# A change to a kernel

A Trainium2 kernel in raw Bass. Each change is traced through the code before it is run; then its result is given, and at the end why.

## The inputs

From the reference program:

~~~python
kernel_name = 'mk_audio_tower_d1_tok_audfeat256_r4_5b3251'
~~~

The reference program's inputs, by name, type and shape:

~~~text
x: float32 [16, 256, 64]
L0_tok_w: float32 [5, 1, 64]
L0_tok_b: float32 [64]
L0_tok_gamma: float32 [64]
L0_tok_beta: float32 [64]
L0_tok_alpha: float32 [64]
L0_attn_rotations: float32 [1, 64, 4, 4]
L0_attn_norm1_g: float32 [64]
L0_attn_norm1_b: float32 [64]
L0_attn_q_w: float32 [64, 64]
L0_attn_kv_w: float32 [64, 128]
L0_attn_norm2_g: float32 [64]
L0_attn_norm2_b: float32 [64]
L0_attn_fc1_w: float32 [64, 256]
L0_attn_fc1_b: float32 [256]
L0_attn_fc2_w: float32 [256, 64]
L0_attn_fc2_b: float32 [64]
L0_ffn_Wr: float32 [64, 8]
L0_ffn_W1s: float32 [64, 256]
L0_ffn_b1s: float32 [256]
L0_ffn_W2s: float32 [256, 64]
L0_ffn_b2s: float32 [64]
L0_ffn_W1p: float32 [8, 64, 256]
L0_ffn_b1p: float32 [8, 256]
L0_ffn_W2p: float32 [8, 256, 64]
L0_ffn_b2p: float32 [8, 64]
~~~

## The kernel

This version passes the check below. Parts that the changes do not touch are left out, as marked.

~~~python
from contextlib import ExitStack
import numpy as np
import concourse.bass as bass
from concourse import mybir
F32 = mybir.dt.float32
F16 = mybir.dt.float16
U32 = mybir.dt.uint32
ALU = mybir.AluOpType
ACT = mybir.ActivationFunctionType
AX = mybir.AxisListType.X
P = 128
C = 64
E = 8
FF = 256
NB, T2 = 16, 256
T = T2 // 2
GN_EPS = 1e-3
LN_EPS = 1e-5
TAPS = 5
HASHES, BUCKETS, HEADS = 4, 8, 8
M = HASHES * BUCKETS
GB = 4
GROUPS = NB // GB
TOK = GB * T
PAIRS = E // 2
CHUNKS = 2 + 2 * E
STEPS = CHUNKS // 2
MASKED = float(2.0 ** 100)
TINY = 1e-30
FULL = 8192.0
STAGE_SLOTS = 18
STAGE_AT = (0, 10, 20, 30)
MOE_RATE = 2
STEP_SLOT = [2 * k + 3 for k in range(STEPS - 1)] + [CHUNKS]
Z_SLOT = [STEP_SLOT[2 + 2 * j] for j in range(PAIRS)]
MBC_SLOT = {4: (0, 1), 5: (2, 3)}
LAST = CHUNKS + 1
MOE_STRIDE = CHUNKS
def schedule():
    order, tick, turn = [], 0, 0
    turns = [[(g, turn - MOE_STRIDE * g) for g in range(GROUPS) if 0 <= turn - MOE_STRIDE * g <= LAST]
             for turn in range(MOE_STRIDE * (GROUPS - 1) + LAST + 1)]
    while turn < len(turns):
        stages = [(g, tick - STAGE_AT[g]) for g in range(GROUPS) if 0 <= tick - STAGE_AT[g] < STAGE_SLOTS]
        order += [("head", g, slot) for g, slot in stages]
        for k in range(MOE_RATE if stages or tick < STAGE_AT[-1] else 1):
            if turn < len(turns) and all(tick >= STAGE_AT[g] + STAGE_SLOTS for g, _ in turns[turn]):
                order += [("moe", g, slot) for g, slot in turns[turn]]
                turn += 1
            if k == 0:
                order += [("stage", g, slot) for g, slot in stages]
        tick += 1
    return order
ORDER = schedule()
def expert(n):
    return (n - 2) // 4 * 2 + (n - 2) % 2
def part(n):
    return (n - 2) // 2 % 2
def columns(sections):
    at, starts = 0, {}
    for name, width in sections:
        starts[name] = at
        at += width
    return starts, at
STEM, N_STEM = columns([("conv_w", TAPS * C), ("conv_b", C), ("gamma", C), ("beta", C), ("alpha", C), ("fc2_b", C)])
EARLY, N_EARLY = columns([
# ... lines 67 to 70 left out
LATE, N_LATE = columns([("w1s", FF), ("w1p", E * FF), ("fc2", 2 * C), ("w2s", 2 * C), ("w2p", E * 2 * C)])
def constants():
# ... lines 73 to 77 left out
    kcol = np.zeros((P, 1), np.float32)
    kcol[C], kcol[C + 1] = MASKED, -MASKED
    return {
        "ident": np.eye(P),
        "fold": np.tile(np.eye(C), (2, 1)),
        "hmask": hmask,
        "vmask": np.concatenate([p // M + 4 * h == chan // 8 for h in range(2)], 1),
        "pri": np.tile(8.0 - np.arange(BUCKETS), (P, 1)),
        "iota": np.tile(np.arange(E), (P, 1)),
# ... lines 87 to 89 left out
def build(nc, xp, stem_d, early_d, late_d, out):
    (WQ, WROT, WFC1, WR, W1S, W1P), NW = (0, 64, 96, 352, 360, 616), 616 + E * FF
    SEGS = [(WQ, C), (WROT, 32), (WFC1, FF), (WR, E), (W1S, FF), (W1P, E * FF)]
    HEAD = 4
    ctx = ExitStack()
    with ctx:
        def sb(name, shape, dt=F32):
            return ctx.enter_context(nc.sbuf_tensor(name, shape, dt))
        def ring(name, shape, dt=F32):
            pair = [sb(f"{name}{k}", shape, dt) for k in range(2)]
            return lambda g: pair[g % 2]
        stem = sb("stem", [P, N_STEM])
        early = sb("early", [P, N_EARLY])
        late = sb("late", [P, N_LATE])
        ident16 = sb("ident16", [P, P], F16)
        sel16 = sb("sel16", [16, PAIRS, P], F16)
# ... lines 106 to 110 left out
        y_all = sb("y_all", [P, NB, C])
        wall = sb("wall", [P, WR])
# ... lines 113 to 122 left out
        gb1 = sb("gb1", [C, C + 1])
        kaug = sb("kaug", [C + 2, C + 1])
        vaug = sb("vaug", [C + 2, C])
# ... lines 126 to 129 left out
        yc = ring("yc", [P, GB, C])
        ysq = ring("ysq", [P, GB, C])
        sqs = ring("sqs", [P, GB])
        gve = ring("gve", [P, GB])
# ... lines 134 to 157 left out
        vbd = ring("vbd", [P, GB, 2, P])
# ... lines 159 to 168 left out
        h2 = ring("h2", [P, GB, C])
        xf = ring("xf", [P, GB, C])
        xs3 = ring("xs3", [P, GB, 2, C], F16)
        xT3 = ring("xT3", [P, TOK], F16)
# ... lines 173 to 186 left out
        def bank(name, shape):
            return ctx.enter_context(nc.psum_tensor(name, shape, F32))
        H = bank("H", [P, 2, 512])
        Y = bank("Y", [P, 2, 512])
        S = bank("S", [P, 2, 512])
        Tb = bank("Tb", [P, 512])
        Ub = bank("Ub", [P, 512])
        U16 = Ub[:, :].bitcast(F16)
        names = """
            x_in0 x_in1 x_in2 x_in3 stem_in early_in late_in static pool_step prep_step
            gained gb1 misc_ps misc consts16 amax_head amax_rest wmax_head wmax_rest scale_head scale_rest
            hi_head hi_rest lo_head lo_rest conv0 conv_rest
            stage_step ysum mean yc ysq sqs var gve grstd vv1 rr1 xhat xh1 xl1 xt1_ps xT1 q_ps qT rot_ps
# ... lines 200 to 204 left out
        s = {n: ctx.enter_context(nc.semaphore(n)) for n in names}
        class Chain:
            def __init__(self, eng, sem):
                self.eng, self.sem, self.n = eng, sem, 0
            def link(self, ins):
                self.n += 1
                ins.then_inc(self.sem, 1)
                self.eng.wait_ge(self.sem, self.n)
        def bc(ap, axis, shape):
            return ap.unsqueeze(axis).to_broadcast(shape)
        def sec(name, n, rows=P):
            return early[0:rows, EARLY[name]:EARLY[name] + n]
        def stem_row(name):
            return bc(stem[:, STEM[name]:STEM[name] + C], 1, [P, GB, C])
        def seg_src(k):
            at, n = SEGS[k]
            if k < 3:
                return wall[:, at:at + n]
            return sec("wr", n) if k == 3 else late[:, LATE["w1s" if k == 4 else "w1p"]:][:, 0:n]
        def late_w(name, *dims):
            return late[:, LATE[name]:LATE[name] + int(np.prod(dims)) * C]
# ... lines 226 to 228 left out
        CW = stem[:, STEM["conv_w"]:STEM["conv_w"] + TAPS * C]
        stored = [s[f"stored{g}"] for g in range(GROUPS)]
        x_in = [s[f"x_in{g}"] for g in range(GROUPS)]
        XROW = xp.shape[1] * C
        block = ctx.enter_context(nc.Block())
        @block.sync
        def _(sp):
            for g in range(GROUPS):
                src = bass.AP(xp.tensor, g * GB * XROW, [[2 * C, P], [XROW, GB], [1, TAPS * C]])
                sp.dma_start(x_taps[:, g, :, :], src).then_inc(x_in[g], 16)
                if g == 0:
                    sp.dma_start(late[:, :], late_d).then_inc(s["late_in"], 16)
            for g in range(GROUPS):
                sp.wait_ge(s["ot"], g + 1)
                sp.dma_start(out[GB * g:GB * g + GB].rearrange("b t c -> t b c"), ot(g)[:, :, :]).then_inc(stored[g], 16)
            for g in range(GROUPS):
                sp.wait_ge(stored[g], 16)
        @block.gpsimd
        def _(pool):
# ... lines 248 to 252 left out
            pool.sem_inc(s["static"], 1)
            def conv_piece(g, k):
                if k == 0:
                    pool.wait_ge(s["stem_in"], 16)
                    pool.wait_ge(x_in[g], 16)
                if k < 5:
                    tap = slice(C * k, C * k + C)
                    chain.link(pool.tensor_tensor(prod[:, :, tap], x_taps[:, g, :, tap], bc(CW[:, tap], 1, [P, GB, C]), ALU.mult))
                elif k < 7:
                    a, b, n = ((0, 128, 128), (0, 64, 64))[k - 5]
                    chain.link(pool.tensor_tensor(prod[:, :, a:a + n], prod[:, :, a:a + n], prod[:, :, b:b + n], ALU.add))
                elif k == 7:
                    chain.link(pool.tensor_tensor(prod[:, :, 0:64], prod[:, :, 0:64], prod[:, :, 256:320], ALU.add))
                else:
                    ins = pool.tensor_tensor(y_all[:, GB * g:GB * g + GB, :], prod[:, :, 0:64], stem_row("conv_b"), ALU.add)
                    ins.then_inc(s["conv_rest"], 1)
                    pool.wait_ge(s["conv_rest"], g)
            def rsqrt(ready, out_ap, in_ap, exponent, done, g):
                pool.wait_ge(s[ready], g + 1)
                pool.tensor_tensor(out_ap, in_ap, exponent, ALU.pow).then_inc(s[done], 1)
            def split_low(xs, full, high, done, g):
                pool.wait_ge(s[high], g + 1)
                pool.tensor_tensor(xs[:, :, 1, :], full, xs[:, :, 0, :], ALU.subtract).then_inc(s[done], 1)
            def moe(g, slot):
                for j in range(PAIRS):
                    if slot == Z_SLOT[j]:
                        if j == 0:
                            pool.wait_ge(s["zsum_init"], g + 1)
                        else:
                            pool.wait_ge(s["zadd"], PAIRS * g + j)
                        pool.wait_ge(s["z"], PAIRS * g + j + 1)
                        pool.tensor_tensor(zsum(g)[:, :], zsum(g)[:, :], zt[:, j % 2, :], ALU.add).then_inc(s["zadd"], 1)
            def stage(g, slot):
                if slot == 3:
# ... lines 287 to 289 left out
                elif slot == 5:
                    split_low(xs1(g), xhat(g)[:, :, 0:C], "xh1", "xl1", g)
                elif slot == 6:
                    chain.link(pool.tensor_tensor(rb(g)[:, :, :], h1(g)[:, :, :], stem_row("fc2_b"), ALU.add))
                elif slot == 12:
                    rsqrt("vv2", rr2(g)[:, :], vv2(g)[:, :], nhalf[:, 0:GB], "rr2", g)
                elif slot == 13:
                    split_low(xs2(g), yhat(g)[:, :, :], "yh", "yl", g)
                elif slot == 14:
                    pool.tensor_tensor(rb(g)[:, :, :], rb(g)[:, :, :], r(g)[:, :, :], ALU.add).then_inc(s["rb"], 1)
                elif slot == 15:
                    rsqrt("vv3", rr3(g)[:, :], vv3(g)[:, :], nhalf[:, 0:GB], "rr3", g)
                elif slot == 16:
                    split_low(xs3(g), xf(g)[:, :, :], "xh3", "xl3", g)
            def maxima(lo, hi, ready, done):
                pool.wait_ge(s[ready], 1)
                pool.partition_all_reduce(w_max[:, lo:hi], w_amax[:, lo:hi], P, bass.bass_isa.ReduceOp.max).then_inc(s[done], 1)
            maxima(0, HEAD, "amax_head", "wmax_head")
            pieces = [(g, k) for g in range(1, GROUPS) for k in range(9)]
            for part_, g, slot in ORDER:
                if part_ == "head":
                    continue
                (moe if part_ == "moe" else stage)(g, slot)
                if part_ == "stage" and pieces:
                    conv_piece(*pieces.pop(0))
                    if g == 0 and slot < 3:
                        conv_piece(*pieces.pop(0))
                        conv_piece(*pieces.pop(0))
                if (part_, g, slot) == ("stage", 0, 8):
                    maxima(HEAD, 6, "amax_rest", "wmax_rest")
        @block.scalar
        def _(act):
            act.dma_start(stem[:, :], stem_d).then_inc(s["stem_in"], 16)
            act.dma_start(early[:, :], early_d).then_inc(s["early_in"], 16)
            def high_parts(lo, hi, scaled, done):
                act.wait_ge(s[scaled], 1)
                for k in range(lo, hi):
                    at, n = SEGS[k]
                    ins = act.activation(w_hi[:, at:at + n], seg_src(k), ACT.Copy, scale=w_scale[:, k:k + 1])
                ins.then_inc(s[done], 1)
            def copy(ready, out_ap, in_ap, done, g):
                act.wait_ge(s[ready], g + 1)
                act.activation(out_ap, in_ap, ACT.Copy).then_inc(s[done], 1)
            def moe(g, slot):
                if slot < CHUNKS:
                    n = CHUNKS * g + slot
                    act.wait_ge(s["mm1"], n + 1)
                    if n >= 4:
                        act.wait_ge(s["mm2"], (n - 4) // 2 + 1)
# ... lines 339 to 357 left out
            def stage(g, slot):
# ... lines 359 to 366 left out
                elif slot == 10:
                    act.wait_ge(s["ssub"], g + 1)
                    act.activation(sexp(g)[:, :, :], sexp(g)[:, :, :], ACT.Exp).then_inc(s["sexp"], 1)
                elif slot == 11:
                    copy("et_ps", eT(g)[:, :, :].rearrange("p a b -> p (a b)"), S[:, :, :].rearrange("p a b -> p (a b)"),
                         "eT", g)
                elif slot == 13:
                    copy("yhat", xs2(g)[:, :, 0, :], yhat(g)[:, :, :], "yh", g)
                elif slot == 16:
                    copy("xf", xs3(g)[:, :, 0, :], xf(g)[:, :, :], "xh3", g)
            def head(g, slot):
                if slot == 6:
                    copy("xt1_ps", xT1(g)[:, :], U16[:, 0:TOK], "xT1", g)
                elif slot == 7:
                    act.wait_ge(s["q_ps"], g + 1)
                    act.activation(qT(g)[0:C, :], S[0:C, 0, :], ACT.Identity, bias=bq[:, 0:1],
                                   scale=inv_q[0:C, 0:1]).then_inc(s["qT"], 1)
                elif slot == 14:
                    copy("xt2_ps", xT2(g)[:, :], U16[:, 0:TOK], "xT2", g)
                elif slot == 15:
                    for c in range(2):
                        act.wait_ge(s["fc1_ps"], 2 * g + c + 1)
                        act.activation(fg(g)[:, c, :], S[:, c, :], ACT.Gelu, bias=bfc1[:, c:c + 1],
                                       scale=w_inv[:, 2:3]).then_inc(s["fg"], 1)
                elif slot == 17:
                    if g >= 2:
                        act.wait_ge(s["mm1"], CHUNKS * (g - 1))
                    copy("xt3_ps", xT3(g)[:, :], U16[:, 0:TOK], "xT3", g)
            for part_, g, slot in ORDER:
                {"head": head, "stage": stage, "moe": moe}[part_](g, slot)
                if (part_, g, slot) == ("stage", 0, 1):
                    high_parts(0, HEAD, "scale_head", "hi_head")
                if (part_, g, slot) == ("stage", 0, 8):
                    high_parts(HEAD, 6, "scale_rest", "hi_rest")
        @block.vector
        def _(dve):
            prep = Chain(dve, s["prep_step"])
            chain = Chain(dve, s["stage_step"])
            mchain = Chain(dve, s["moe_step"])
            def maxima(lo, hi, done):
                for k in range(lo, hi):
                    ins = dve.tensor_reduce(w_amax[:, k:k + 1], seg_src(k), AX, ALU.max, apply_absolute_value=True)
                ins.then_inc(s[done], 1)
            def scales(lo, hi, ready, done):
                dve.wait_ge(s[ready], 1)
                prep.link(dve.tensor_scalar(w_some[:, lo:hi], w_max[:, lo:hi], TINY, None, ALU.max))
                prep.link(dve.tensor_scalar(w_pow[:, lo:hi].bitcast(U32), w_some[:, lo:hi].bitcast(U32), 0x7F800000, None,
                                            ALU.bitwise_and))
                prep.link(dve.tensor_scalar(w_inv[:, lo:hi], w_pow[:, lo:hi], 1.0 / FULL, None, ALU.mult))
                dve.reciprocal(w_scale[:, lo:hi], w_inv[:, lo:hi]).then_inc(s[done], 1)
                dve.wait_ge(s[done], 1)
            def low_parts(lo, hi, high, done):
                dve.wait_ge(s[high], 1)
                for k in range(lo, hi):
                    at, n = SEGS[k]
                    ins = dve.scalar_tensor_tensor(w_lo[:, at:at + n], seg_src(k), w_scale[:, k:k + 1],
                                                   w_hi[:, at:at + n], ALU.mult, ALU.subtract)
                ins.then_inc(s[done], 1)
            def conv_first():
                q = sexp(0)[:, :, :].rearrange("p a m -> p (a m)")
                q = q[:, 0:GB * TAPS * C - GB * C].rearrange("p (b n) -> p b n", b=GB)
                taps = x_taps[:, 0, :, :]
                y = y_all[:, 0:GB, :]
                dve.wait_ge(s["stem_in"], 16)
                dve.wait_ge(x_in[0], 16)
                dve.tensor_tensor(y, taps[:, :, 256:320], bc(CW[:, 256:320], 1, [P, GB, C]), ALU.mult)
                prep.link(dve.tensor_tensor(q, taps[:, :, 0:256], bc(CW[:, 0:256], 1, [P, GB, 4 * C]), ALU.mult))
                dve.tensor_tensor(q[:, :, 0:128], q[:, :, 0:128], q[:, :, 128:256], ALU.add)
                prep.link(dve.tensor_tensor(y, y, stem_row("conv_b"), ALU.add))
                prep.link(dve.tensor_tensor(q[:, :, 0:64], q[:, :, 0:64], q[:, :, 64:128], ALU.add))
                dve.tensor_tensor(y, y, q[:, :, 0:64], ALU.add).then_inc(s["conv0"], 1)
                dve.wait_ge(s["conv0"], 1)
            def stats(k, src, g):
                for b in range(GB):
                    ins = dve.bn_stats(st(g)[:, k, b, :], src[:, b, :])
                chain.link(ins)
                for b in range(GB):
                    ins = dve.bn_aggr(mv(g)[:, k, b, :], st(g)[:, k, b, :])
                chain.link(ins)
            def normalise(k, dst, src, rstd, g):
                for b in range(GB):
                    ins = dve.tensor_scalar(dst[:, b, 0:C], src[:, b, :], mv(g)[:, k, b, 0:1], rstd[:, b:b + 1],
                                            ALU.subtract, ALU.mult)
                return ins
            def moe(g, slot):
# ... lines 452 to 482 left out
                if slot == LAST:
# ... lines 484 to 486 left out
                    dve.tensor_tensor(ot(g)[:, :, :], Y[:, 1, 0:GB * C].rearrange("p (b c) -> p b c", b=GB), h2(g)[:, :, :],
                                      ALU.add).then_inc(s["ot"], 1)
            def stage(g, slot):
                y = y_all[:, GB * g:GB * g + GB, :]
                hashed = [P, GB * HASHES, BUCKETS]
                if slot == 0:
                    if g > 0:
                        dve.wait_ge(s["conv_rest"], g)
                    if g >= 2:
                        dve.wait_ge(s["xT3"], g - 1)
                    dve.tensor_reduce(ysum(g)[:, :], y, AX, ALU.add).then_inc(s["ysum"], 1)
                elif slot == 2:
                    dve.wait_ge(s["ysq"], g + 1)
                    dve.tensor_reduce(sqs(g)[:, :], ysq(g)[:, :, :], AX, ALU.add).then_inc(s["sqs"], 1)
                elif slot == 4:
                    dve.wait_ge(s["grstd"], g + 1)
                    for b in range(GB):
                        ins = dve.scalar_tensor_tensor(yc(g)[:, b, :], yc(g)[:, b, :], grstd(g)[:, b:b + 1],
# ... lines 505 to 534 left out
                elif slot == 9:
# ... lines 536 to 540 left out
                    dve.tensor_tensor(
                        vbd(g)[:, :, :, 0:C], Ub[:, P:P + GB * C].rearrange("p (b c) -> p b c", b=GB).unsqueeze(2).to_broadcast(
                            [P, GB, 2, C]),
                        sec("vmask", 2 * C).rearrange("p (k c) -> p k c", k=2).unsqueeze(1).to_broadcast(
                            [P, GB, 2, C]), ALU.mult).then_inc(s["kvbd"], 1)
                elif slot == 10:
                    dve.wait_ge(s["scores"], g + 1)
                    sc = S[:, :, :].rearrange("p a (b m) -> p (a b) m", m=M)
                    chain.link(dve.tensor_reduce(smax(g)[:, :], sc, AX, ALU.max))
                    dve.tensor_tensor(sexp(g)[:, :, :], sc, bc(smax(g)[:, :], 2, [P, GB * HEADS, M]), ALU.subtract).then_inc(
                        s["ssub"], 1)
                elif slot == 12:
                    dve.wait_ge(s["pv_ps"], g + 1)
                    pv = Tb[:, :].rearrange("p (b c) -> p b c", b=GB)
                    chain.link(dve.reciprocal(rden(g)[:, :, :], pv[:, :, C:2 * C:8]))
                    chain.link(dve.tensor_tensor(
                        r(g)[:, :, :].rearrange("p b (h d) -> p b h d", h=HEADS),
                        pv[:, :, 0:C].rearrange("p b (h d) -> p b h d", h=HEADS),
                        rden(g)[:, :, :].unsqueeze(3).to_broadcast([P, GB, HEADS, 8]), ALU.mult))
                    dve.tensor_tensor(r(g)[:, :, :], r(g)[:, :, :], xa(g)[:, :, :], ALU.add).then_inc(s["r"], 1)
                    dve.wait_ge(s["r"], g + 1)
                    stats(1, r(g), g)
                    dve.tensor_scalar(vv2(g)[:, :], mv(g)[:, 1, :, 1], LN_EPS, None, ALU.add).then_inc(s["vv2"], 1)
                elif slot == 13:
                    dve.wait_ge(s["rr2"], g + 1)
                    normalise(1, yhat(g), r(g), rr2(g), g).then_inc(s["yhat"], 1)
                elif slot == 15:
                    dve.wait_ge(s["fc2_ps"], g + 1)
                    dve.wait_ge(s["rb"], g + 1)
                    dve.tensor_tensor(h2(g)[:, :, :], Tb[:, 0:GB * C].rearrange("p (b c) -> p b c", b=GB), rb(g)[:, :, :],
                                      ALU.add).then_inc(s["h2"], 1)
                    dve.wait_ge(s["h2"], g + 1)
                    stats(2, h2(g), g)
                    dve.tensor_scalar(vv3(g)[:, :], mv(g)[:, 2, :, 1], LN_EPS, None, ALU.add).then_inc(s["vv3"], 1)
                elif slot == 16:
                    dve.wait_ge(s["rr3"], g + 1)
                    normalise(2, xf(g), h2(g), rr3(g), g).then_inc(s["xf"], 1)
            def head(g, slot):
                if slot == 1:
                    dve.wait_ge(s["mean"], g + 1)
                    dve.tensor_tensor(yc(g)[:, :, :], y_all[:, GB * g:GB * g + GB, :], bc(Ub[:, 0:GB], 2, [P, GB, C]),
                                      ALU.subtract).then_inc(s["yc"], 1)
                elif slot == 3:
                    dve.wait_ge(s["var"], g + 1)
                    dve.tensor_scalar(gve(g)[:, :], Tb[:, 0:GB], GN_EPS, None, ALU.add).then_inc(s["gve"], 1)
            conv_first()
            dve.wait_ge(s["early_in"], 16)
            dve.tensor_scalar(gb1[:, 0:C], sec("ident", C, C), sec("g1", 1, C), None, ALU.mult)
            dve.tensor_copy(gb1[:, C:C + 1], sec("b1", 1, C)).then_inc(s["gb1"], 1)
            wrot = wall[:, WROT:WROT + 32].rearrange("p (h k i) -> p h k i", h=HASHES, k=2)
            rot_in = sec("rot", 16).rearrange("p (h i) -> p h i", h=HASHES)
            dve.tensor_scalar(wall[:, WQ:WQ + C], sec("q", C), sec("g1", 1), None, ALU.mult)
            dve.tensor_scalar(wrot[:, :, 0, :], rot_in, sec("g1", 1), None, ALU.mult)
            dve.tensor_scalar(wrot[:, :, 1, :], rot_in, sec("g1", 1), -1.0, ALU.mult, ALU.mult)
            prep.link(dve.tensor_scalar(wall[:, WFC1:WFC1 + FF], sec("fc1", FF), sec("g2", 1), None, ALU.mult))
            maxima(0, HEAD, "amax_head")
            for part_, g, slot in ORDER:
                {"head": head, "stage": stage, "moe": moe}[part_](g, slot)
                if (part_, g) != ("stage", 0):
                    continue
                if slot == 0:
                    scales(0, HEAD, "wmax_head", "scale_head")
                    dve.tensor_scalar(inv_q[:, :], w_inv[:, 0:1], 8.0 ** -0.5, None, ALU.mult)
                    dve.tensor_scalar(inv_r[:, :], w_inv[:, 3:4], 0.5, None, ALU.mult)
                    dve.wait_ge(s["misc_ps"], 1)
                    dve.wait_ge(s["static"], 1)
                    misc = Y[:, 0, :]
                    dve.tensor_copy(kaug[0:C + 1, 0:C], misc[0:C + 1, 0:C])
                    dve.tensor_copy(kaug[C:C + 2, C:C + 1], early[C:C + 2, EARLY["kcol"]:EARLY["kcol"] + 1])
                    dve.tensor_copy(vaug[0:C + 1, :], misc[0:C + 1, C:2 * C])
                    dve.tensor_scalar(bq[:, :], misc[0:C, 128:129], 8.0 ** -0.5, None, ALU.mult)
                    for k, sign in enumerate((1.0, -1.0)):
                        dve.tensor_scalar(brot[:, :, :, k, :], misc[0:1, 130:146].rearrange("p (h i) -> p h i", h=HASHES)
                                          .unsqueeze(1).to_broadcast([1, GB, HASHES, 4]), w_scale[0:1, 1:2], sign,
                                          ALU.mult, ALU.mult)
                    dve.tensor_tensor(bfc1[:, :], misc[:, 146:148], sec("fc1_b", 2), ALU.add).then_inc(s["misc"], 1)
                if slot == 2:
                    dve.tensor_copy(sel16[:, :, :].rearrange("p j k -> p (j k)"), sec("sel", PAIRS * P, 16))
                    for k in range(2):
                        dve.tensor_copy(vbd(k)[:, :, :, C:2 * C], sec("vmask", 2 * C).rearrange("p (k c) -> p k c", k=2)
                                        .unsqueeze(1).to_broadcast([P, GB, 2, C]))
                    dve.tensor_copy(ident16[:, :], sec("ident", P)).then_inc(s["consts16"], 1)
                if slot == 3:
                    low_parts(0, HEAD, "hi_head", "lo_head")
                if slot == 4:
                    dve.wait_ge(s["late_in"], 16)
                    maxima(HEAD, 6, "amax_rest")
                if slot == 8:
                    scales(HEAD, 6, "wmax_rest", "scale_rest")
                if slot == 11:
                    low_parts(HEAD, 6, "hi_rest", "lo_rest")
        @block.tensor
        def _(pe):
            ident = sec("ident", P)
            held = {}
            def take(*banks):
                for b in banks:
                    if b in held:
                        pe.wait_ge(*held[b])
            def lend(b, sem, value):
                held[b] = (s[sem], value)
            def split_product(out_ap, at, n, rhs):
                pe.matmul(out_ap, w_hi[:, at:at + n], rhs, start=True, stop=False)
                return pe.matmul(out_ap, w_lo[:, at:at + n], rhs, start=False, stop=True)
            def transposes(xs, low, done, g):
                take("U")
                pe.wait_ge(s[low], g + 1)
                for b in range(GB):
                    ins = pe.transpose(U16[:, P * b:P * b + P], xs[:, b, :, :].rearrange("p k c -> p (k c)"), ident16[:, :])
                ins.then_inc(s[done], 1)
# ... lines 651 to 799 left out
                elif slot == 16:
                    transposes(xs3(g), "xl3", "xt3_ps", g)
                    lend("U", "xT3", g + 1)
            misc = Y[:, 0, :]
            pe.wait_ge(s["early_in"], 16)
            pe.wait_ge(s["gb1"], 1)
            pe.matmul(misc[0:C + 1, 0:2 * C], gb1[:, :], sec("kv", 2 * C, C), start=True, stop=True)
            pe.matmul(misc[0:C, 128:129], sec("q", C, C), sec("b1", 1, C), start=True, stop=True)
            pe.matmul(misc[0:1, 130:146], sec("b1", 1, C), sec("rot", 16, C), start=True, stop=True)
            for c in range(2):
                ins = pe.matmul(misc[:, 146 + c:147 + c], early[0:C, EARLY["fc1"] + P * c:EARLY["fc1"] + P * c + P],
                                sec("b2", 1, C), start=True, stop=True)
            ins.then_inc(s["misc_ps"], 1)
            pe.wait_ge(s["static"], 1)
            for part_, g, slot in ORDER:
                if (part_, g, slot) == ("stage", 0, 5):
                    pe.wait_ge(s["consts16"], 1)
                    pe.wait_ge(s["misc"], 1)
                    pe.wait_ge(s["lo_head"], 1)
                if (part_, g, slot) == ("moe", 0, 0):
                    pe.wait_ge(s["lo_rest"], 1)
                    pe.wait_ge(s["late_in"], 16)
                if part_ != "head":
                    (moe if part_ == "moe" else stage)(g, slot)
def lay_out(a):
    def both(w):
        return np.tile(w.reshape(C, -1), (2, 1))
    def everywhere(v):
        return np.tile(v.reshape(1, -1), (P, 1))
    def by_feature(w):
        return w.reshape(-1, P, C).transpose(1, 0, 2).reshape(P, -1)
    parts = {
        "conv_w": everywhere(a["L0_tok_w"]), "conv_b": everywhere(a["L0_tok_b"]), "gamma": everywhere(a["L0_tok_gamma"]),
        "beta": everywhere(a["L0_tok_beta"]), "alpha": everywhere(a["L0_tok_alpha"]), "fc2_b": everywhere(a["L0_attn_fc2_b"]),
        "b1p": a["L0_ffn_b1p"].reshape(-1, P).T, "b1s": a["L0_ffn_b1s"].reshape(-1, P).T,
        "fc1_b": a["L0_attn_fc1_b"].reshape(-1, P).T, "b2p": a["L0_ffn_b2p"].reshape(-1, P).T,
        "b2s": np.pad(a["L0_ffn_b2s"], (0, C))[:, None],
        "g1": both(a["L0_attn_norm1_g"]), "b1": both(a["L0_attn_norm1_b"]),
        "g2": both(a["L0_attn_norm2_g"]), "b2": both(a["L0_attn_norm2_b"]),
        "q": both(a["L0_attn_q_w"]), "rot": both(a["L0_attn_rotations"]), "fc1": both(a["L0_attn_fc1_w"]),
        "wr": both(a["L0_ffn_Wr"]), "kv": both(a["L0_attn_kv_w"]),
        "w1s": both(a["L0_ffn_W1s"]), "w1p": both(a["L0_ffn_W1p"].transpose(1, 0, 2)),
        "fc2": by_feature(a["L0_attn_fc2_w"]), "w2s": by_feature(a["L0_ffn_W2s"]), "w2p": by_feature(a["L0_ffn_W2p"]),
        **constants(),
    }
    packed = {name: np.ascontiguousarray(np.concatenate([np.asarray(parts[k], np.float32) for k in starts], 1))
              for name, starts in (("stem", STEM), ("early", EARLY), ("late", LATE))}
    return {"xp": np.pad(a["x"], ((0, 0), (1, 2), (0, 0))), **packed}
def kernel(**inputs):
# ... lines 849 to 853 left out
    for name in ("xp", "stem", "early", "late"):
        arrays[f"in_{name}_dram"] = laid[name]
        aps.append(nc.dram_tensor(f"in_{name}_dram", laid[name].shape, F32, kind="ExternalInput").ap())
    out = nc.dram_tensor("out_0_dram", (NB, T, C), F32, kind="ExternalOutput").ap()
# ... lines 858 to 861 left out
~~~

## The check

Each version is built for the chip and then run in the instruction-level simulator with its race detector on. The run must end, and the outputs must be finite and agree with the reference within bounds. A version can fail by a data race, a semaphore race, a deadlock, NaN or inf, wrong values, a read of memory that it has not written, or a refusal by the build. The simulator fills memory that was never written with NaN and refuses most reads of bytes that still belong to an earlier tile.

## Change 1, to the kernel above

~~~diff
--- before.py
+++ after.py
@@ -28,30 +28,54 @@
 MASKED = float(2.0 ** 100)
 TINY = 1e-30
 FULL = 8192.0
-STAGE_SLOTS = 18
-STAGE_AT = (0, 10, 20, 30)
-MOE_RATE = 2
 STEP_SLOT = [2 * k + 3 for k in range(STEPS - 1)] + [CHUNKS]
 Z_SLOT = [STEP_SLOT[2 + 2 * j] for j in range(PAIRS)]
 MBC_SLOT = {4: (0, 1), 5: (2, 3)}
-LAST = CHUNKS + 1
-MOE_STRIDE = CHUNKS
-def schedule():
-    order, tick, turn = [], 0, 0
-    turns = [[(g, turn - MOE_STRIDE * g) for g in range(GROUPS) if 0 <= turn - MOE_STRIDE * g <= LAST]
-             for turn in range(MOE_STRIDE * (GROUPS - 1) + LAST + 1)]
-    while turn < len(turns):
-        stages = [(g, tick - STAGE_AT[g]) for g in range(GROUPS) if 0 <= tick - STAGE_AT[g] < STAGE_SLOTS]
-        order += [("head", g, slot) for g, slot in stages]
-        for k in range(MOE_RATE if stages or tick < STAGE_AT[-1] else 1):
-            if turn < len(turns) and all(tick >= STAGE_AT[g] + STAGE_SLOTS for g, _ in turns[turn]):
-                order += [("moe", g, slot) for g, slot in turns[turn]]
-                turn += 1
-            if k == 0:
-                order += [("stage", g, slot) for g, slot in stages]
-        tick += 1
-    return order
-ORDER = schedule()
+LAST = CHUNKS + 2
+STAGE_TURNS = {
+    "pe": {0: 0.7, 2: 2.5, 5: 11.8, 6: 13.1, 7: 15.8, 8: 17.2, 9: 18.3, 10: 22.6, 11: 30.2, 12: 33.3, 13: 43.1,
+           14: 44.4, 15: 48.0, 16: 56.0},
+    "act": {1: 1.6, 5: 10.6, 6: 12.4, 7: 15.0, 8: 17.6, 10: 29.1, 11: 32.2, 13: 41.9, 14: 43.7, 15: 46.5, 16: 54.7,
+            17: 56.6},
+    "dve": {0: 0.0, 1: 1.0, 2: 2.0, 3: 2.8, 4: 4.2, 5: 9.6, 6: 14.1, 7: 16.4, 9: 20.4, 10: 26.1, 12: 36.9, 13: 40.9,
+            15: 50.6, 16: 53.8},
+    "pool": {3: 3.1, 4: 7.8, 5: 11.0, 6: 12.0, 12: 39.8, 13: 42.3, 14: 43.2, 15: 52.7, 16: 55.2},
+}
+MOE_TURN = {"pe": 0.0, "act": 0.3, "dve": 0.5, "pool": 0.6}
+STAGE_AT = (0.0, 20.0, 43.0, 66.0)
+MOE_AT = (57.5, 81.0, 104.0, 127.0)
+MOE_PITCH = (1.25, 1.25, 1.25, 0.9)
+CONV_AT = [0.1, 0.2, 4.4, 4.5, 4.6, 4.7] + [12.5 + 1.5 * k for k in range(9 * (GROUPS - 1) - 6)]
+STAGE_BANKS = [(0, "U", "dve", 1), (2, "T", "dve", 3), (5, "U", "act", 6), (6, "T", "dve", 6), (6, "S", "act", 7),
+               (7, "U", "dve", 7), (8, "T", "act", 8), (9, "U", "dve", 9), (10, "S", "dve", 10), (11, "S", "act", 11),
+               (12, "T", "dve", 12), (13, "U", "act", 14), (14, "S", "act", 15), (15, "T", "dve", 15),
+               (16, "U", "act", 17)]
+MOE_BANKS = [(0, "T", "dve", 0), (3, "U", "act", 3), (4, "S", "act", 4), (5, "S", "act", 5)]
+def place():
+    at = {("stage", g, engine, slot): STAGE_AT[g] + x
+          for g in range(GROUPS) for engine, slots in STAGE_TURNS.items() for slot, x in slots.items()}
+    at |= {("moe", g, engine, slot): MOE_AT[g] + MOE_PITCH[g] * slot + x
+           for g in range(GROUPS) for engine, x in MOE_TURN.items() for slot in range(LAST + 1)}
+    while True:
+        held = sorted((at[part, g, "pe", slot], at[part, g, engine, last], bank, part, g)
+                      for part, banks in (("stage", STAGE_BANKS), ("moe", MOE_BANKS))
+                      for g in range(GROUPS) for slot, bank, engine, last in banks)
+        clashes = [(b[0], a[1], *b[3:]) for k, a in enumerate(held) for b in held[k + 1:]
+                   if a[2] == b[2] and a[3:] != b[3:] and b[0] <= a[1]]
+        clashes += [(at["moe", g, "pe", 0], at["stage", g, "act", 17], "moe", g)
+                    for g in range(GROUPS) if at["moe", g, "pe", 0] <= at["stage", g, "act", 17]]
+        if not clashes:
+            return at
+        start, free, part, g = min(clashes)
+        for turn, x in at.items():
+            if x >= start and (turn[:2] == (part, g) or part == turn[0] == "moe" and turn[1] > g):
+                at[turn] = x + free - start + 0.05
+PLACED = place()
+def turns(engine):
+    found = [(at, part, g, slot) for (part, g, who, slot), at in PLACED.items() if who == engine]
+    if engine == "pool":
+        found += [(at, "conv", 1 + k // 9, k % 9) for k, at in enumerate(CONV_AT)]
+    return [turn[1:] for turn in sorted(found)]
 def expert(n):
     return (n - 2) // 4 * 2 + (n - 2) % 2
 def part(n):
@@ -191,9 +215,10 @@
         S = bank("S", [P, 2, 512])
         Tb = bank("Tb", [P, 512])
         Ub = bank("Ub", [P, 512])
+        misc, misc_kv = Y[:, 0, :], Y[:, 1, :]
         U16 = Ub[:, :].bitcast(F16)
         names = """
-            x_in0 x_in1 x_in2 x_in3 stem_in early_in late_in static pool_step prep_step
+            augmented x_in0 x_in1 x_in2 x_in3 stem_in early_in late_in static pool_step prep_step
             gained gb1 misc_ps misc consts16 amax_head amax_rest wmax_head wmax_rest scale_head scale_rest
             hi_head hi_rest lo_head lo_rest conv0 conv_rest
             stage_step ysum mean yc ysq sqs var gve grstd vv1 rr1 xhat xh1 xl1 xt1_ps xT1 q_ps qT rot_ps
@@ -237,6 +262,8 @@
                 src = bass.AP(xp.tensor, g * GB * XROW, [[2 * C, P], [XROW, GB], [1, TAPS * C]])
                 sp.dma_start(x_taps[:, g, :, :], src).then_inc(x_in[g], 16)
                 if g == 0:
+                    sp.dma_start(early[:, :], early_d).then_inc(s["early_in"], 16)
+                if g == 1:
                     sp.dma_start(late[:, :], late_d).then_inc(s["late_in"], 16)
             for g in range(GROUPS):
                 sp.wait_ge(s["ot"], g + 1)
@@ -290,6 +317,8 @@
                 elif slot == 5:
                     split_low(xs1(g), xhat(g)[:, :, 0:C], "xh1", "xl1", g)
                 elif slot == 6:
+                    if g >= 2:
+                        pool.wait_ge(s["h2"], g - 1)
                     chain.link(pool.tensor_tensor(rb(g)[:, :, :], h1(g)[:, :, :], stem_row("fc2_b"), ALU.add))
                 elif slot == 12:
                     rsqrt("vv2", rr2(g)[:, :], vv2(g)[:, :], nhalf[:, 0:GB], "rr2", g)
@@ -304,23 +333,15 @@
             def maxima(lo, hi, ready, done):
                 pool.wait_ge(s[ready], 1)
                 pool.partition_all_reduce(w_max[:, lo:hi], w_amax[:, lo:hi], P, bass.bass_isa.ReduceOp.max).then_inc(s[done], 1)
-            maxima(0, HEAD, "amax_head", "wmax_head")
-            pieces = [(g, k) for g in range(1, GROUPS) for k in range(9)]
-            for part_, g, slot in ORDER:
-                if part_ == "head":
-                    continue
-                (moe if part_ == "moe" else stage)(g, slot)
-                if part_ == "stage" and pieces:
-                    conv_piece(*pieces.pop(0))
-                    if g == 0 and slot < 3:
-                        conv_piece(*pieces.pop(0))
-                        conv_piece(*pieces.pop(0))
-                if (part_, g, slot) == ("stage", 0, 8):
+            for part_, g, slot in turns("pool"):
+                {"conv": conv_piece, "moe": moe, "stage": stage}[part_](g, slot)
+                if (part_, g, slot) == ("conv", 1, 1):
+                    maxima(0, HEAD, "amax_head", "wmax_head")
+                if (part_, g, slot) == ("stage", 0, 6):
                     maxima(HEAD, 6, "amax_rest", "wmax_rest")
         @block.scalar
         def _(act):
             act.dma_start(stem[:, :], stem_d).then_inc(s["stem_in"], 16)
-            act.dma_start(early[:, :], early_d).then_inc(s["early_in"], 16)
             def high_parts(lo, hi, scaled, done):
                 act.wait_ge(s[scaled], 1)
                 for k in range(lo, hi):
@@ -374,8 +395,7 @@
                     copy("yhat", xs2(g)[:, :, 0, :], yhat(g)[:, :, :], "yh", g)
                 elif slot == 16:
                     copy("xf", xs3(g)[:, :, 0, :], xf(g)[:, :, :], "xh3", g)
-            def head(g, slot):
-                if slot == 6:
+                elif slot == 6:
                     copy("xt1_ps", xT1(g)[:, :], U16[:, 0:TOK], "xT1", g)
                 elif slot == 7:
                     act.wait_ge(s["q_ps"], g + 1)
@@ -392,10 +412,22 @@
                     if g >= 2:
                         act.wait_ge(s["mm1"], CHUNKS * (g - 1))
                     copy("xt3_ps", xT3(g)[:, :], U16[:, 0:TOK], "xT3", g)
-            for part_, g, slot in ORDER:
-                {"head": head, "stage": stage, "moe": moe}[part_](g, slot)
+            act.wait_ge(s["early_in"], 16)
+            act.activation(ident16[:, :], sec("ident", P), ACT.Copy)
+            for k in range(2):
+                act.activation(vbd(k)[:, :, :, C:2 * C], sec("vmask", 2 * C).rearrange("p (k c) -> p k c", k=2)
+                               .unsqueeze(1).to_broadcast([P, GB, 2, C]), ACT.Copy)
+            act.activation(sel16[:, :, :].rearrange("p j k -> p (j k)"), sec("sel", PAIRS * P, 16), ACT.Copy).then_inc(
+                s["consts16"], 1)
+            for part_, g, slot in turns("act"):
+                (moe if part_ == "moe" else stage)(g, slot)
                 if (part_, g, slot) == ("stage", 0, 1):
                     high_parts(0, HEAD, "scale_head", "hi_head")
+                    act.wait_ge(s["misc_ps"], 1)
+                    act.wait_ge(s["static"], 1)
+                    act.activation(kaug[0:C + 1, 0:C], misc_kv[0:C + 1, 0:C], ACT.Copy)
+                    act.activation(kaug[C:C + 2, C:C + 1], early[C:C + 2, EARLY["kcol"]:EARLY["kcol"] + 1], ACT.Copy)
+                    act.activation(vaug[0:C + 1, :], misc_kv[0:C + 1, C:2 * C], ACT.Copy).then_inc(s["augmented"], 1)
                 if (part_, g, slot) == ("stage", 0, 8):
                     high_parts(HEAD, 6, "scale_rest", "hi_rest")
         @block.vector
@@ -493,11 +525,17 @@
                     if g > 0:
                         dve.wait_ge(s["conv_rest"], g)
                     if g >= 2:
-                        dve.wait_ge(s["xT3"], g - 1)
+                        dve.wait_ge(s["pv_ps"], g - 1)
                     dve.tensor_reduce(ysum(g)[:, :], y, AX, ALU.add).then_inc(s["ysum"], 1)
+                elif slot == 1:
+                    dve.wait_ge(s["mean"], g + 1)
+                    dve.tensor_tensor(yc(g)[:, :, :], y, bc(Ub[:, 0:GB], 2, [P, GB, C]), ALU.subtract).then_inc(s["yc"], 1)
                 elif slot == 2:
                     dve.wait_ge(s["ysq"], g + 1)
                     dve.tensor_reduce(sqs(g)[:, :], ysq(g)[:, :, :], AX, ALU.add).then_inc(s["sqs"], 1)
+                elif slot == 3:
+                    dve.wait_ge(s["var"], g + 1)
+                    dve.tensor_scalar(gve(g)[:, :], Tb[:, 0:GB], GN_EPS, None, ALU.add).then_inc(s["gve"], 1)
                 elif slot == 4:
                     dve.wait_ge(s["grstd"], g + 1)
                     for b in range(GB):
@@ -551,6 +589,8 @@
                         s["ssub"], 1)
                 elif slot == 12:
                     dve.wait_ge(s["pv_ps"], g + 1)
+                    if g >= 2:
+                        dve.wait_ge(s["xT3"], g - 1)
                     pv = Tb[:, :].rearrange("p (b c) -> p b c", b=GB)
                     chain.link(dve.reciprocal(rden(g)[:, :, :], pv[:, :, C:2 * C:8]))
                     chain.link(dve.tensor_tensor(
@@ -575,59 +615,41 @@
                 elif slot == 16:
                     dve.wait_ge(s["rr3"], g + 1)
                     normalise(2, xf(g), h2(g), rr3(g), g).then_inc(s["xf"], 1)
-            def head(g, slot):
-                if slot == 1:
-                    dve.wait_ge(s["mean"], g + 1)
-                    dve.tensor_tensor(yc(g)[:, :, :], y_all[:, GB * g:GB * g + GB, :], bc(Ub[:, 0:GB], 2, [P, GB, C]),
-                                      ALU.subtract).then_inc(s["yc"], 1)
-                elif slot == 3:
-                    dve.wait_ge(s["var"], g + 1)
-                    dve.tensor_scalar(gve(g)[:, :], Tb[:, 0:GB], GN_EPS, None, ALU.add).then_inc(s["gve"], 1)
             conv_first()
-            dve.wait_ge(s["early_in"], 16)
-            dve.tensor_scalar(gb1[:, 0:C], sec("ident", C, C), sec("g1", 1, C), None, ALU.mult)
-            dve.tensor_copy(gb1[:, C:C + 1], sec("b1", 1, C)).then_inc(s["gb1"], 1)
-            wrot = wall[:, WROT:WROT + 32].rearrange("p (h k i) -> p h k i", h=HASHES, k=2)
-            rot_in = sec("rot", 16).rearrange("p (h i) -> p h i", h=HASHES)
-            dve.tensor_scalar(wall[:, WQ:WQ + C], sec("q", C), sec("g1", 1), None, ALU.mult)
-            dve.tensor_scalar(wrot[:, :, 0, :], rot_in, sec("g1", 1), None, ALU.mult)
-            dve.tensor_scalar(wrot[:, :, 1, :], rot_in, sec("g1", 1), -1.0, ALU.mult, ALU.mult)
-            prep.link(dve.tensor_scalar(wall[:, WFC1:WFC1 + FF], sec("fc1", FF), sec("g2", 1), None, ALU.mult))
-            maxima(0, HEAD, "amax_head")
-            for part_, g, slot in ORDER:
-                {"head": head, "stage": stage, "moe": moe}[part_](g, slot)
+            for part_, g, slot in turns("dve"):
+                (moe if part_ == "moe" else stage)(g, slot)
                 if (part_, g) != ("stage", 0):
                     continue
                 if slot == 0:
+                    dve.wait_ge(s["early_in"], 16)
+                    dve.tensor_scalar(gb1[:, 0:C], sec("ident", C, C), sec("g1", 1, C), None, ALU.mult)
+                    dve.tensor_copy(gb1[:, C:C + 1], sec("b1", 1, C)).then_inc(s["gb1"], 1)
+                    wrot = wall[:, WROT:WROT + 32].rearrange("p (h k i) -> p h k i", h=HASHES, k=2)
+                    rot_in = sec("rot", 16).rearrange("p (h i) -> p h i", h=HASHES)
+                    dve.tensor_scalar(wall[:, WQ:WQ + C], sec("q", C), sec("g1", 1), None, ALU.mult)
+                    dve.tensor_scalar(wrot[:, :, 0, :], rot_in, sec("g1", 1), None, ALU.mult)
+                    dve.tensor_scalar(wrot[:, :, 1, :], rot_in, sec("g1", 1), -1.0, ALU.mult, ALU.mult)
+                    prep.link(dve.tensor_scalar(wall[:, WFC1:WFC1 + FF], sec("fc1", FF), sec("g2", 1), None, ALU.mult))
+                    maxima(0, HEAD, "amax_head")
+                if slot == 3:
                     scales(0, HEAD, "wmax_head", "scale_head")
                     dve.tensor_scalar(inv_q[:, :], w_inv[:, 0:1], 8.0 ** -0.5, None, ALU.mult)
                     dve.tensor_scalar(inv_r[:, :], w_inv[:, 3:4], 0.5, None, ALU.mult)
                     dve.wait_ge(s["misc_ps"], 1)
-                    dve.wait_ge(s["static"], 1)
-                    misc = Y[:, 0, :]
-                    dve.tensor_copy(kaug[0:C + 1, 0:C], misc[0:C + 1, 0:C])
-                    dve.tensor_copy(kaug[C:C + 2, C:C + 1], early[C:C + 2, EARLY["kcol"]:EARLY["kcol"] + 1])
-                    dve.tensor_copy(vaug[0:C + 1, :], misc[0:C + 1, C:2 * C])
                     dve.tensor_scalar(bq[:, :], misc[0:C, 128:129], 8.0 ** -0.5, None, ALU.mult)
                     for k, sign in enumerate((1.0, -1.0)):
                         dve.tensor_scalar(brot[:, :, :, k, :], misc[0:1, 130:146].rearrange("p (h i) -> p h i", h=HASHES)
                                           .unsqueeze(1).to_broadcast([1, GB, HASHES, 4]), w_scale[0:1, 1:2], sign,
                                           ALU.mult, ALU.mult)
                     dve.tensor_tensor(bfc1[:, :], misc[:, 146:148], sec("fc1_b", 2), ALU.add).then_inc(s["misc"], 1)
-                if slot == 2:
-                    dve.tensor_copy(sel16[:, :, :].rearrange("p j k -> p (j k)"), sec("sel", PAIRS * P, 16))
-                    for k in range(2):
-                        dve.tensor_copy(vbd(k)[:, :, :, C:2 * C], sec("vmask", 2 * C).rearrange("p (k c) -> p k c", k=2)
-                                        .unsqueeze(1).to_broadcast([P, GB, 2, C]))
-                    dve.tensor_copy(ident16[:, :], sec("ident", P)).then_inc(s["consts16"], 1)
-                if slot == 3:
+                if slot == 4:
                     low_parts(0, HEAD, "hi_head", "lo_head")
-                if slot == 4:
+                if slot == 5:
                     dve.wait_ge(s["late_in"], 16)
                     maxima(HEAD, 6, "amax_rest")
-                if slot == 8:
+                if slot == 7:
                     scales(HEAD, 6, "wmax_rest", "scale_rest")
-                if slot == 11:
+                if slot == 10:
                     low_parts(HEAD, 6, "hi_rest", "lo_rest")
         @block.tensor
         def _(pe):
@@ -800,27 +822,29 @@
                 elif slot == 16:
                     transposes(xs3(g), "xl3", "xt3_ps", g)
                     lend("U", "xT3", g + 1)
-            misc = Y[:, 0, :]
-            pe.wait_ge(s["early_in"], 16)
-            pe.wait_ge(s["gb1"], 1)
-            pe.matmul(misc[0:C + 1, 0:2 * C], gb1[:, :], sec("kv", 2 * C, C), start=True, stop=True)
-            pe.matmul(misc[0:C, 128:129], sec("q", C, C), sec("b1", 1, C), start=True, stop=True)
-            pe.matmul(misc[0:1, 130:146], sec("b1", 1, C), sec("rot", 16, C), start=True, stop=True)
-            for c in range(2):
-                ins = pe.matmul(misc[:, 146 + c:147 + c], early[0:C, EARLY["fc1"] + P * c:EARLY["fc1"] + P * c + P],
-                                sec("b2", 1, C), start=True, stop=True)
-            ins.then_inc(s["misc_ps"], 1)
+            def small_products():
+                pe.wait_ge(s["early_in"], 16)
+                pe.wait_ge(s["gb1"], 1)
+                pe.matmul(misc_kv[0:C + 1, 0:2 * C], gb1[:, :], sec("kv", 2 * C, C), start=True, stop=True)
+                pe.matmul(misc[0:C, 128:129], sec("q", C, C), sec("b1", 1, C), start=True, stop=True)
+                pe.matmul(misc[0:1, 130:146], sec("b1", 1, C), sec("rot", 16, C), start=True, stop=True)
+                for c in range(2):
+                    ins = pe.matmul(misc[:, 146 + c:147 + c], early[0:C, EARLY["fc1"] + P * c:EARLY["fc1"] + P * c + P],
+                                    sec("b2", 1, C), start=True, stop=True)
+                ins.then_inc(s["misc_ps"], 1)
             pe.wait_ge(s["static"], 1)
-            for part_, g, slot in ORDER:
+            for part_, g, slot in turns("pe"):
                 if (part_, g, slot) == ("stage", 0, 5):
                     pe.wait_ge(s["consts16"], 1)
                     pe.wait_ge(s["misc"], 1)
                     pe.wait_ge(s["lo_head"], 1)
+                    pe.wait_ge(s["augmented"], 1)
                 if (part_, g, slot) == ("moe", 0, 0):
                     pe.wait_ge(s["lo_rest"], 1)
                     pe.wait_ge(s["late_in"], 16)
-                if part_ != "head":
-                    (moe if part_ == "moe" else stage)(g, slot)
+                (moe if part_ == "moe" else stage)(g, slot)
+                if (part_, g, slot) == ("stage", 0, 0):
+                    small_products()
 def lay_out(a):
     def both(w):
         return np.tile(w.reshape(C, -1), (2, 1))
~~~

### Trace

1. Hunks in order.
 - Constants: `schedule()`/`ORDER` give way to `STAGE_TURNS`, `MOE_AT`, `place()` and `turns(engine)`. `LAST` goes from 19 to 20 (`CHUNKS` is 18).
 - Banks and names: `misc` is `Y[:, 0, :]`, `misc_kv` is `Y[:, 1, :]`. Semaphore `augmented` is new.
 - sync: `early` is loaded on this queue, and `late` after `x_in1`.
 - gpsimd: a wait on `h2` before `rb`. The `maxima` calls move.
 - scalar: `head` joins `stage`. `ident16`, `vbd`, `sel16`, `kaug` and `vaug` are written here.
 - vector: slot 0 waits on `pv_ps`, slot 12 gains the `xT3` wait, and `head` joins `stage`. Preparation moves behind slots 0, 3, 4, 5, 7, 10, and the `static` wait goes.
 - tensor: `small_products()` runs after stage (0, 0), with a new wait on `augmented`.

2. Can the start of group 0 lock up? PE turn 0 (0.7) needs `ysum`, which DVE slot 0 gives. DVE then waits `early_in`, writes `gb1`, and issues `maxima(0, HEAD)`. PE runs `small_products()` on `gb1` and posts `misc_ps`. Pool runs conv (1,0) and (1,1) at 0.1 and 0.2, which need only DMAs, then waits `amax_head`. DVE slot 1 needs `mean`, already issued. ACT slot 1 gives `ysq`. DVE slot 2 gives `sqs`, PE slot 2 gives `var`, DVE slot 3 gives `gve`. Only then does DVE wait `wmax_head`, and Pool has posted it before its own slot 3. ACT waits `scale_head` after slot 1, and DVE waits `hi_head` after slot 4. No circle there.

3. And the rest segments? DVE posts `amax_rest` after slot 5 (9.6). Pool waits for it after slot 6 (12.0). DVE waits `wmax_rest` after slot 7 (16.4). ACT waits `scale_rest` after slot 8 (17.6). DVE waits `hi_rest` after slot 10 (26.1), with `ssub` already issued. PE wants `lo_rest` at moe (0,0), at 57.5 or later. Each producer turn lies below its waiter.

4. New writers. ACT waits `early_in` before `ident16`, `vbd` and `sel16`. `consts16` rides the last one, and ACT's queue is strict FIFO. PE waits `consts16` before stage (0,5). DVE slot 9 writes `vbd(g)[:, :, :, 0:C]` while ACT wrote columns `C:2 * C`, so the bytes are disjoint. The operands are SBUF at partition 0, legal for ACT.

5. `kaug` and `vaug`: ACT waits `misc_ps` and `static`, reads `misc_kv` in Y bank 1, and the last write posts `augmented`. PE waits for it before (0,5). Meanwhile DVE reads `misc` in Y bank 0. Do they collide? The Trainium skill's PSUM page puts a collision on one bank and quadrant; these are different banks. That is why `kv` was moved out of bank 0. PE's four `misc` products finish before `misc_ps`. The printed bank table gives stages U, T and S only; moe starts after `lo_rest`, which DVE posts long after reading `misc`. The ACT read is closed by `augmented` too.

6. Does DVE lose something with the `static` wait? PE waits `static` before its first turn, and DVE slot 1 waits `mean`, which PE posts afterwards. DVE's reads after slot 3 are therefore behind `static` anyway. `brot`, `bq` and `bfc1` come from `misc`, `w_scale` and `early`; `misc` on the last covers them for PE and, through it, ACT.

7. The weakened wait: slot 0 for g >= 2 waits `pv_ps` at g-1 instead of `xT3`. What does group g-2 still read after its pv product?
 - `h1(g)`: read by Pool slot 6 of g-2, which the wait of the slot 5 transposes does not cover, because they wait only for `xl1` from Pool slot 5. DVE slot 4 of g waits `grstd` at g+1, posted by Pool slot 3 of g. That follows slot 6 of g-2, whose `chain.link` made Pool wait. Ordered.
 - `rb(g)`: Pool slot 6 overwrites what DVE slot 15 of g-2 reads. `pool.wait_ge(s["h2"], g - 1)` closes it: value 1 for g=2, 2 for g=3.
 - `r(g)`: Pool slot 14 of g-2 reads it; DVE slot 12 of g now waits `xT3` at g-1. `xl3` comes from Pool slot 16, so slot 14 lies behind it. `yhat`, `xf` and `vv2` are covered too.
 - `xs1`, `xT1`, `sexp`, `eT`: readers precede or are the pv product on PE, whose matmuls complete in order.

8. Do these waits agree with the turns? g=2: `h2` posts near 50.6, Pool slot 6 at 55.0. g=3: 70.6 against 78.0. `xT3` of g=0 at 56.6 against 79.9; of g=1 at 76.6 against 102.9. `pv_ps` of g=0 at 33.3 against 43.0. The `mm1` wait at ACT slot 17 for g=2 wants 18, reached at PE moe slot 17, 57.5 + 21.25 = 78.75, against 99.6. For g=3, 102.25 against 122.6.

9. Does `place()` break orders? T of stage 1 is held 53.3 to 56.9, and stage 2 wants it at 56.1. Every stage 2 turn at or above 56.1 moves by 0.85, on all engines, so its T use becomes 56.95 to 57.95. Moe 0 T at 57.5 then moves to about 58.0, with later moe groups. A shift moves everything from `start` up, so edges inside a group keep their direction. The second clash list keeps PE moe 0 after ACT slot 17.

10. `h2(g)` at DVE slot 15 of stage 2 overwrites what moe 0 LAST reads on DVE, and no printed wait sets the issue order of the two. Moe 0 slot 20 lies at 57.5 + 25 + 0.5 = 83.0; stage 2 slot 15 at 93.6. For group 3: 106.5 against 116.6. The shifts found are near one unit, far below ten. The read is issued first on the same in-order engine, which alone does not make the overwrite safe; DVE's wait on `fc2_ps` before slot 15 likely covers the read.

11. `LAST` of 20 and overlapping moe groups: DVE moe (1,1) at 82.75 now precedes (0,20) at 83.0. PE's first step of moe 1 is `STEP_SLOT[0]` = 3, at 84.75. For the last pair, DVE (2,20) is at 129.5 and PE (3,3) at 127 + 2.7 = 129.7. Still the right side. ACT (1,2) waits `mm2` of 9, posted by step 8 at slot 18 (80.0), earlier than 83.8. The guard on Y and the DVE moe body are left out, so nothing rests on them.

12. Convolutions: `CONV_AT` has 6 + 21 = 27 entries. Group 1 ends at 15.5 against 20.0, group 2 at 29.0 against 43.0, group 3 at 42.5 against 66.0. They wait only on DMAs and Pool. ACT slots 6, 7, 14, 15, 17 do not repeat the printed 10, 11, 13, 16; slots 1, 5 and 8 are in the omitted lines.

13. Weighing: no fault found. The riskiest new access is the DVE write of `h1(g)` under the weaker `pv_ps` wait, closed by `dve.wait_ge(s["grstd"], g + 1)`; next comes the unguarded `h2` order, held by ten units of placement. What remains is the unprinted moe body under the new interleaving. The version is expected to pass.

Verdict before the run: it passes the check (chance of passing: 81 in 100).

### Result

The version passed the check.

## Why change 1 passed

A near version failed with a data race:

~~~text
PsumBankConflict: PSUM bank conflict (core 0): Activation READ(Y) and the earlier DVE READ(Y) both use PSUM bank 2, partitions 0-31, and nothing orders them: the earlier instruction is DVE instruction #30 and engine Activation is only synchronized with DVE instructions through #24.
Prior Instruction I-732 : DVE TensorTensor out=[dt.float32@bfc1_set:[[2, 128], [1, 2]]] in=[dt.float32@Y_set+146:[[1024, 128], [1, 2]], dt.float32@early_set+18:[[1358, 128], [1, 2]]] op=AluOpType.add  update:S[misc]++1
Current Instruction I-292 : ACT Activation wait:S[static]>=1 out=[dt.float32@kaug_set:[[65, 65], [1, 64]]] in=[dt.float32@Y_set:[[1024, 65], [1, 64]], 0, 1, 0] func=ActivationFunctionType.Copy 
~~~

From that version to this one (the hunks that bear on the fault; 4 others are left out):

~~~diff
--- before.py
+++ after.py
@@ -214,5 +216,5 @@
         Tb = bank("Tb", [P, 512])
         Ub = bank("Ub", [P, 512])
-        misc = Y[:, 0, :]
+        misc, misc_kv = Y[:, 0, :], Y[:, 1, :]
         U16 = Ub[:, :].bitcast(F16)
         names = """
@@ -422,7 +426,7 @@
                     act.wait_ge(s["misc_ps"], 1)
                     act.wait_ge(s["static"], 1)
-                    act.activation(kaug[0:C + 1, 0:C], misc[0:C + 1, 0:C], ACT.Copy)
+                    act.activation(kaug[0:C + 1, 0:C], misc_kv[0:C + 1, 0:C], ACT.Copy)
                     act.activation(kaug[C:C + 2, C:C + 1], early[C:C + 2, EARLY["kcol"]:EARLY["kcol"] + 1], ACT.Copy)
-                    act.activation(vaug[0:C + 1, :], misc[0:C + 1, C:2 * C], ACT.Copy).then_inc(s["augmented"], 1)
+                    act.activation(vaug[0:C + 1, :], misc_kv[0:C + 1, C:2 * C], ACT.Copy).then_inc(s["augmented"], 1)
                 if (part_, g, slot) == ("stage", 0, 8):
                     high_parts(HEAD, 6, "scale_rest", "hi_rest")
@@ -820,5 +826,5 @@
                 pe.wait_ge(s["early_in"], 16)
                 pe.wait_ge(s["gb1"], 1)
-                pe.matmul(misc[0:C + 1, 0:2 * C], gb1[:, :], sec("kv", 2 * C, C), start=True, stop=True)
+                pe.matmul(misc_kv[0:C + 1, 0:2 * C], gb1[:, :], sec("kv", 2 * C, C), start=True, stop=True)
                 pe.matmul(misc[0:C, 128:129], sec("q", C, C), sec("b1", 1, C), start=True, stop=True)
                 pe.matmul(misc[0:1, 130:146], sec("b1", 1, C), sec("rot", 16, C), start=True, stop=True)
~~~

The fragile place is the split of the small products between two readers. The starting kernel read all of `misc` on DVE. This change moves the `kaug` and `vaug` copies to ACT, while DVE still reads the rest for `bq`, `brot` and `bfc1`. Both engines are released by `misc_ps`, and nothing orders one after the other.

`misc, misc_kv = Y[:, 0, :], Y[:, 1, :]` keeps this right. PE writes the kv product to `misc_kv`, ACT reads only there, and DVE reads only `misc`. The near version kept everything in `Y[:, 0, :]`. Its message names exactly that pair: I-732, the `bfc1` add reading Y at +146, and I-292, the `kaug` copy reading Y, both in PSUM bank 2, partitions 0-31.

The rule is in the message and in the Trainium skill's PSUM page: two engines on one bank and quadrant at the same time collide, two reads and disjoint columns included. The page reports wrong data and error status on trn2, so the near version's fault would be real there whenever the two reads overlap in time (not run).

The weaker slot 0 wait on `pv_ps` is matched by `pool.wait_ge(s["h2"], g - 1)` for `rb` and by the `xT3` wait at slot 12 for `r`.

The trace in hindsight. The forecast was right. Step 5 decided it and gave the true cause, the separate banks; step 7 closed the replaced wait.

Step 9's figures are false. "T of stage 1 is held 53.3 to 56.9" uses unshifted turns. The first clash is stage 0 slot 12 on T at 33.3, against stage 1's T from 33.1 to 34.1. That moves stage 0 by 0.85, its T then lasts to 37.75, and stage 1 from 37.2 moves 0.6, so its hold is at least 53.9 to 57.5. Stage 2 must then move from 56.1 by at least 1.45, not 0.85.

Step 10's "near one unit" is too small as well. Stage 1's slot 10 then holds S from 43.2 to 46.7, which pushes stage 0's slot 14 from 44.4 to 46.75, a shift of 2.35. ACT slot 17 of stage 0 ends up at 58.95 or later, so PE's moe 0 starts at 59.0 or later, not near 58.0.

Steps 8, 10 and 11 compare unshifted turns, so their margins are estimates. Step 7's `h1` and `grstd` lines and step 2's `ysq` rest partly on left-out code. The simulator's pass settles the `h2` and moe-overlap doubts for its check only.

To carry over. When readers of one PSUM tile are divided between ACT and DVE, check the bank and quadrant each reads, not only the columns, and look for an ordering between the two readers, because a shared producer semaphore gives none.
